# A change to a kernel

A Trainium2 kernel in raw Bass. Each change is traced through the code before it is run; then its result is given, and at the end why.

## The inputs

From the reference program:

~~~python
kernel_name = 'mk_seq_preln_d1_jaxref_r2_f092b4'
_drawn_inputs = setup_inputs
def setup_inputs(seed: int=0):
    np.random.seed(seed)
    _w = jnp.asarray
    def _L0_attn_setup():
        import jax, jax.numpy as jnp
        import numpy as np
        import math
        B, L, D, N = (8, 2048, 512, 16)
        key = jax.random.key(seed)
        k1, k2, k3, k4, k5, k6 = jax.random.split(key, 6)
        return {'x': jax.random.normal(k1, (B, L, D), dtype=jnp.float32), 'delta': jax.random.normal(k2, (D, N, 1), dtype=jnp.float32), 'alpha': jax.random.normal(k3, (D, N, 1), dtype=jnp.float32), 'beta': jax.random.normal(k4, (D, N, 1), dtype=jnp.float32), 'gamma': jax.random.normal(k5, (D, N), dtype=jnp.float32), 'omega': jax.random.normal(k6, (D,), dtype=jnp.float32)}
    _L0_attn_in = _L0_attn_setup()
    def _L0_ffn_setup():
        import jax, jax.numpy as jnp
        import numpy as np
        SL, BS, HS = (1024, 4, 512)
        FF = 2048
        E, RANK, TOPK = (8, 64, 2)
        key = jax.random.key(seed)
        ks = jax.random.split(key, 7)
        s = 0.02
        return {'x': jax.random.normal(ks[0], (SL, BS, HS), jnp.float32), 'expert_weights': jax.random.uniform(ks[1], (SL * BS, TOPK), jnp.float32), 'expert_indices': jax.random.randint(ks[2], (SL * BS, TOPK), 0, E).astype(jnp.int32), 'w1_A': jax.random.normal(ks[3], (E * RANK, HS), jnp.float32) * s, 'w1_B': jax.random.normal(ks[4], (E * RANK, FF), jnp.float32) * s, 'w2_A': jax.random.normal(ks[5], (E * RANK, FF), jnp.float32) * s, 'w2_B': jax.random.normal(ks[6], (E * RANK, HS), jnp.float32) * s}
    _L0_ffn_in = _L0_ffn_setup()
    _d = {'L0_attn_x': _L0_attn_in['x'], 'L0_attn_delta': _L0_attn_in['delta'], 'L0_attn_alpha': _L0_attn_in['alpha'], 'L0_attn_beta': _L0_attn_in['beta'], 'L0_attn_gamma': _L0_attn_in['gamma'], 'L0_attn_omega': _L0_attn_in['omega'], 'L0_ffn_expert_weights': _L0_ffn_in['expert_weights'], 'L0_ffn_expert_indices': _L0_ffn_in['expert_indices'], 'L0_ffn_w1_A': _L0_ffn_in['w1_A'], 'L0_ffn_w1_B': _L0_ffn_in['w1_B'], 'L0_ffn_w2_A': _L0_ffn_in['w2_A'], 'L0_ffn_w2_B': _L0_ffn_in['w2_B']}
    _x0 = _d['L0_attn_x']
    _d['L0_attn_x'] = jax.random.normal(jax.random.fold_in(jax.random.key(seed), 1), (8, 4096, 512), dtype=_x0.dtype)
    del _x0
    return _d
def setup_inputs(seed=0):
    import zlib
    import numpy as np
    out = dict(_drawn_inputs(seed))
    spreads = {}
    factors = {'L0_ffn_expert_weights': 8.0,
     'L0_ffn_w1_A': 8.0,
     'L0_ffn_w1_B': 8.0,
     'L0_ffn_w2_A': 8.0,
     'L0_ffn_w2_B': 8.0}
    for name, (base, spread) in spreads.items():
        noise = np.random.default_rng([zlib.crc32(name.encode()), seed]).standard_normal(out[name].shape)
        drawn = base * np.exp(spread * noise) if base else spread * noise
        out[name] = jnp.asarray(drawn.astype(out[name].dtype))
    for name, factor in factors.items():
        out[name] = (out[name] * factor).astype(out[name].dtype)
    return out
~~~

## The kernel

This version passes the check below. Parts that the changes do not touch are left out, as marked.

~~~python
from contextlib import ExitStack
import concourse.bass as bass
from concourse import mybir
F32 = mybir.dt.float32
I32 = mybir.dt.int32
ALU = mybir.AluOpType
ACT = mybir.ActivationFunctionType
AX_X = mybir.AxisListType.X
P = 128
FAR = 1e36
TINY = 1e-30
EPS = 1e-5
def wait(eng, sem, value):
    if isinstance(value, int) and value <= 0:
        return
    eng.wait_ge(sem, value)
def now(eng, *values):
    for v in values:
        if not isinstance(v, int):
            eng.compute_val(v)
def hold(eng, sem, value, met):
    now(eng, value)
    eng.wait_ge(met, 1)
    wait(eng, sem, value)
def build(nc, x, delta, alpha, beta, gamma, omega, ew, ei, w1a, w1b, w2a, w2b, out, ei_experts=8):
    B, L, D = x.shape
    N = gamma.shape[1]
    CH = L // P
    HB = P // CH
    NH = B // HB
    DG = D // P
    R = B * CH
    UC = P // N
    NU = D // UC
    UT = P // UC
    KD = 2 * UC
    NK = D // KD
    SB = KD // 2
    BT = UT // 2
    NT = NH * DG
    NB = NT * BT
    QB = UC // 2
    CR = 2 * P
# ... lines 44 to 49 stand in the diff
    PR = P // PIECES
    YP = CH // PR
    ZR = P // 4
    assert UC == 8 and NH == 2 and HB * NH == B and NL % LBUF == 0
    E = ei_experts
    RANK = w1a.shape[0] // E
    T = ei.shape[0]
    TK = ei.shape[1]
    FF = w1b.shape[1]
    ER = E * RANK
    KC = D // P
    FC = FF // P
# ... lines 62 to 70 left out
    assert T == L and PIECES % 4 == 0
    assert TK * TT == 2 * NK and TT * 4 == P
# ... lines 73 to 75 left out
    o_rows = out.rearrange("b (c s) d -> s (b c) d", s=P)
    o_tok = out.rearrange("b l d -> (b l) d")
    ctx = ExitStack()
    with ctx:
        def sb(name, shape, dt=F32):
            return ctx.enter_context(nc.sbuf_tensor(name, shape, dt))
        def sem(name):
            return ctx.enter_context(nc.semaphore(name))
        taps_d = nc.dram_tensor("taps_d", [NK, SB, P + ZR, 2], F32).ap()
        decay_d = nc.dram_tensor("decay_d", [NK, P, N, KD], F32).ap()
        y_d = nc.dram_tensor("y_d", [T + 1, D], F32).ap()
        slot_d = nc.dram_tensor("slot_d", [SL, 2], F32).ap()
# ... lines 88 to 94 stand in the diff
        far = sb("far", [P, CR + P])
        half = sb("half", [P, 2])
        carry = sb("carry", [P, 2, (UC + 1) * P])
        chunk_s = sb("chunk_s", [P, 2, P])
        shift_s = sb("shift_s", [P, 2, HB, CH])
        state = sb("state", [P, 2, P])
        mean = sb("mean", [P, R])
        var = sb("var", [P, R])
        rstd = sb("rstd", [P, R])
# ... lines 104 to 115 left out
        zero = xn_row[:, D + 2 * NQ * E:D + 2 * NQ * E + 4 * ZR].rearrange("p (a z) -> p a z", a=2)
        o = D + 2 * NQ * E + 4 * ZR
        slot_init = xn_row[0:NSC, o:o + 2 * P].rearrange("c (p w) -> c p w", w=2)
        assert o + 2 * P <= 2 * UC * P
        loadbuf = xb[:, 1].rearrange("p a b -> p (a b)")[:, D * N:].rearrange("p (k r d) -> p k r d", k=LBUF, r=LR)
        decays = xb[:, 1].rearrange("p a b -> p (a b)")[:, 0:D * N].rearrange("p (k n d) -> p k n d", k=NK, n=N)
# ... lines 122 to 135 left out
        wb_row = wb[:].rearrange("p h s m d -> p (h s m d)")
        w1at = wb_row[:, 0:KC * ER].rearrange("p (c r) -> p c r", c=KC)
        assert KC * ER == SB * 2 * P and FF == SB * 2 * P
        tok_x = wide[:].rearrange("p (k h d) -> p k h d", k=2, h=2)
        turned_taps = wide[0:SB // 2, :].rearrange("p (h k i d) -> p h k i d", h=TB, k=2, d=2)
        taps_in = wide[:].rearrange("p (s m) -> p s m", s=SB)
# ... lines 142 to 145 left out
        w1as = dk[:, 0, :].rearrange("p (c r) -> p c r", c=KC)
# ... lines 147 to 191 left out
        s_par = sem("s_par")
        s_om = sem("s_om")
        s_const = sem("s_const")
        s_prep = sem("s_prep")
        s_tap = sem("s_tap")
        s_own = sem("s_own")
        s_exp = sem("s_exp")
        s_cp = sem("s_cp")
# ... lines 200 to 206 stand in the diff
        s_free = sem("s_free")
        s_load2 = [sem(f"s_load2{k}") for k in range(LR2)]
        s_free2 = sem("s_free2")
# ... lines 210 to 216 stand in the diff
        s_low = sem("s_low")
        s_xn = sem("s_xn")
        s_loc = sem("s_loc")
        s_cs = sem("s_cs")
        s_tr = sem("s_tr")
        s_sh = sem("s_sh")
        s_ca = sem("s_ca")
        s_st = sem("s_st")
        s_pe = sem("s_pe")
        s_ev = sem("s_ev")
        s_out = sem("s_out")
        s_first = sem("s_first")
        s_wl1 = sem("s_wl1")
        s_outb = sem("s_outb")
        s_copy = sem("s_copy")
        s_idx = sem("s_idx")
        s_rt = sem("s_rt")
        s_rp = sem("s_rp")
        s_slot0 = sem("s_slot0")
        s_scat = [sem(f"s_scat{k}") for k in range(SQ)]
        s_sf = sem("s_sf")
        s_slots = sem("s_slots")
        s_wl = sem("s_wl")
# ... lines 240 to 271 left out
        def tile_half(g, i):
            return (i // BT + g) % 2
        xb_row = xb[:].rearrange("p h a b -> p (h a) b")
        def unit_view(eng, g, i, k):
            row = tile_half(g, i) * P
            col = (i % BT) * KD + k * UC
            if not isinstance(i, int):
                row, col = eng.snap(row), eng.snap(col)
            return xb_row[:, bass.ds(row, P), bass.ds(col, UC)]
        def over_tiles(eng, tile, after_rows=None):
# ... lines 282 to 284 left out
            with eng.Fori(2, TT // 2 + 1) as p:
# ... lines 286 to 289 left out
            with eng.Fori(TT // 2 + 1, (NQ - 1) // 2) as p:
# ... lines 291 to 296 left out
        def is_in(q, n):
            return not isinstance(q, int) or q < n
        def expert(eng, q):
            at = q if isinstance(q, int) else eng.snap(q)
            return eng.value_load(t_e[0:1, bass.ds(at, 1)], min_val=0, max_val=E - 1)
        def over_blocks(eng, g, step):
            step(g * NK, True, False)
            with eng.Fori(g * NK + 1, (g + 1) * NK - 1) as i:
                step(i, False, False)
            step((g + 1) * NK - 1, False, True)
        def over_tile_blocks(eng, g, step):
            for t in range(g * DG, (g + 1) * DG):
                step(t * BT, True, False)
                with eng.Fori(t * BT + 1, (t + 1) * BT - 1) as i:
                    step(i, False, False)
                step((t + 1) * BT - 1, False, True)
        def tiles_in(i, g):
            return ((i - g * BT) // BT) * 16 * PIECES
        @block.gpsimd
        def _(pool):
# ... lines 317 to 327 left out
            const(pool.affine_select(out=own[:], in_=own[:], compare_op=ALU.is_ge, fill=0.0,
                                     base=0, pattern=[[-N, UC]], channel_multiplier=1))
            const(pool.affine_select(out=own[:], in_=own[:], compare_op=ALU.is_ge, fill=0.0,
                                     base=N - 1, pattern=[[N, UC]], channel_multiplier=-1))
# ... lines 332 to 335 left out
            const(pool.memset(wb[:, 0, :, :, 0:2 * ZR], 0.0))
            const(pool.memset(near[:], 0.0))
# ... lines 338 to 366 left out
            def keep(n):
                pool.wait_ge(s_load[n % LBUF], 16 * (n // LBUF + 1))
                pool.tensor_copy(xb_row[:, n * LR:(n + 1) * LR, :], loadbuf[:, n % LBUF, :, 0:P]).then_inc(s_keep, 1)
            def send(c):
# ... lines 371 to 374 left out
                pool.indirect_dma_start(
                    out=slot_d, out_offset=bass.IndirectOffsetOnAxis(ap=pos_col[:, c:c + 1], axis=0),
                    in_=row_col[:, 2 * c:2 * c + 2], in_offset=None,
                    bounds_check=SL - 1, oob_is_err=False).then_inc(s_scat[c % SQ], 16)
            def clear(h):
                pool.memset(wb[:, h, :, :, 0:2 * ZR], 0.0).then_inc(s_wz, 1)
            for n in range(NL):
                keep(n)
# ... lines 383 to 395 stand in the diff
                for h in range(2):
                    wait(pool, s_s[2 * (1 - k) + h], 16 * ((q + 1) // 2))
                pool.tensor_copy(pick_s[:, 2 * k:2 * k + 2], slot_s[:, bass.ds(at, 2)]).then_inc(s_pk, 1)
                hold(pool, s_pk, q + 1, s_const)
                for h in range(2):
                    hold(pool, s_ys, 2 * q + h + 1, s_const)
                    pool.indirect_dma_start(
                        out=o_tok[0:T], out_offset=bass.IndirectOffsetOnAxis(ap=pick_s[:, 2 * k + h:2 * k + h + 1], axis=0),
                        in_=route_o[:, 1 - k, h, :], in_offset=None,
                        bounds_check=T - 1, oob_is_err=False, compute_op=ALU.add).then_inc(s_s[2 * k + h], 16)
            def tile_start(i, g):
                return isinstance(i, int) and i % BT == 0 and i != g * NK
            def centres(g):
                def centre(i, first, final):
                    for k in range(2):
                        u = 2 * i + k
                        if k == 0 and tile_start(i, g):
                            place_decays(i)
                        if not (g == 0 and isinstance(i, int) and i < BT):
                            wait(pool, s_x, tiles_in(i, g))
                        wait(pool, s_xn, u - 1)
                        wait(pool, s_st, u - 1)
                        pool.tensor_tensor(cen[:, k, 0:UC // 2].rearrange("p d r -> p r d"),
                                           unit_view(pool, g, i, k)[:, :, 0:UC // 2],
                                           mean[:, g * P:(g + 1) * P][:, :, None].to_broadcast([P, P, UC // 2]),
                                           ALU.subtract).then_inc(s_cen, 1)
                        if g == 1 and first and k == 0:
                            scatter(NQ - 1, 0)
                        if k == 0 and not tile_start(i, g) and not (g == 1 and first):
                            place_decays(i)
                        if g == 0 and first and k == 1:
# ... lines 427 to 437 stand in the diff
            def gather(q, k):
                at = q * 2 if isinstance(q, int) else pool.snap(q * 2)
                wait(pool, s_tt, 2 * (q - 1))
                for h in range(2):
                    wait(pool, s_g[2 * k + h], 16 * (q // 2))
                pool.tensor_copy(pick_g[:, 2 * k:2 * k + 2], slot_g[:, bass.ds(at, 2)]).then_inc(s_pg, 1)
                hold(pool, s_pg, q + 1, s_const)
                for h in range(2):
                    pool.indirect_dma_start(
                        out=tok_x[:, k, h, :], out_offset=None, in_=y_d,
                        in_offset=bass.IndirectOffsetOnAxis(ap=pick_g[:, 2 * k + h:2 * k + h + 1], axis=0),
                        bounds_check=T, oob_is_err=False).then_inc(s_g[2 * k + h], 16)
            def stage_up(q, e):
                col = pool.snap(e * RANK)
                wait(pool, s_a, q)
                pool.tensor_copy(w1as, w1at[:, :, bass.ds(col, RANK)]).then_inc(s_w1, 1)
            def stage_down(q, e, b):
                col = pool.snap(e * RANK)
                wait(pool, s_dn, 4 * (q - 1) + b + 1)
                dst = w2as.rearrange("p (h f) r -> p h f r", h=2)[:, :, 2 * b:2 * b + 2, :]
                src = w2at[:, :, bass.ds(col, RANK)].rearrange("p (h f) r -> p h f r", h=2)[:, :, 2 * b:2 * b + 2, :]
                pool.tensor_copy(dst, src).then_inc(s_w2, 1)
            def tile(q, k, first, rows):
# ... lines 461 to 467 left out
                    pool.wait_ge(s_w1, NQ)
                    clear(0)
                if not first:
                    if isinstance(q, int) and q == 1:
                        pool.wait_ge(s_copy, 64)
                        pool.wait_ge(s_outb, 16 * YP)
                    scatter(q - 1, 1 - k)
                if is_in(q, NQ - 1):
                    for b in range(1, 4):
                        stage_down(q + 1, e, b)
            pool.wait_ge(s_sf, 4)
            pool.wait_ge(s_first, 16 * YP * DG)
            pool.wait_ge(s_yz, 16)
            gather(0, 0)
            gather(1, 1)
            e = expert(pool, 0)
            pool.wait_ge(s_wc, FC)
            for b in range(4):
                stage_down(0, e, b)
            pool.wait_ge(s_wc, FC + KC)
            stage_up(0, e)
            over_tiles(pool, tile)
            pool.wait_ge(s_up, 4 * NQ)
            clear(1)
            place_decays(NK)
            pool.wait_ge(s_dn, 4 * NQ)
            pool.wait_ge(s_dv, 2 * DV_STATS)
            centres(1)
        @block.sync
        def _(sp):
            def piece(g, t, j, per=PR):
                v = ((t + g) % 2) * P + j * per, g * P + j * per, (t % DG) * P
                return [a if isinstance(a, int) else sp.snap(a) for a in v]
            def load_tile(g, t, pieces, stored=None, per=PR):
                for j in pieces:
                    r0, row, d0 = piece(g, t, j, per)
                    if stored is not None:
                        y_done, o_done = stored(j)
                        wait(sp, s_first, y_done)
                        wait(sp, s_out, o_done)
                    sp.dma_start(xb_row[:, bass.ds(r0, per), :], x_rows[:, bass.ds(row, per), bass.ds(d0, P)])\
                      .then_inc(s_x, 16)
            y_rows = y_d[0:T].rearrange("(c s) d -> s c d", s=P)
            def stored(g, t):
                def until(j):
                    if g == 1:
                        return 0, 16 * (PIECES - YP) * (DG - 1) + 16 * PIECES * (t - DG) + 16 * (j + 1)
                    if j < YP:
                        return 16 * YP * t + 16 * (j + 1), 0
                    return 0, 16 * (PIECES - YP) * t + 16 * (j + 1 - YP)
                return until
            def store_tile(g, t, pieces):
                for j in pieces:
                    r0, row, d0 = piece(g, t, j)
                    if g == 0 and j < YP:
                        sp.dma_start(y_rows[:, j * PR:(j + 1) * PR, bass.ds(d0, P)],
                                     xb_row[:, bass.ds(r0, PR), :]).then_inc(s_first, 16)
                    else:
                        sp.dma_start(o_rows[:, bass.ds(row, PR), bass.ds(d0, P)],
                                     xb_row[:, bass.ds(r0, PR), :]).then_inc(s_out, 16)
            for j, a in enumerate((delta, alpha, beta)):
                sp.dma_start(par[:, j, :], a.rearrange("(u d) n o -> u (d n o)", d=UC)).then_inc(s_par, 16)
            sp.dma_start(par[:, 3, :], gamma.rearrange("(u d) n -> u (d n)", d=UC)).then_inc(s_par, 16)
            sp.dma_start(idx[:], ei.rearrange("(p j) k -> p j k", p=P)).then_inc(s_idx, 16)
            sp.dma_start(wgt[:], ew.rearrange("(p j) k -> p j k", p=P)).then_inc(s_idx, 16)
            for k in range(LBUF):
                sp.dma_start(loadbuf[:, k], x_rows[:, k * LR:(k + 1) * LR, :]).then_inc(s_load[k], 16)
            sp.wait_ge(s_const, 1)
            sp.dma_start(om[0:SB // 2], omega.rearrange("(u s d) -> s u d", d=2, s=SB // 2)).then_inc(s_om, 16)
            sp.wait_ge(s_const, NCONST)
            sp.dma_start(slot_d.rearrange("(c p) w -> c p w", p=P), slot_init).then_inc(s_slot0, 16)
            sp.dma_start(y_d[T:T + 1].rearrange("a (p z) -> (a p) z", z=4 * ZR),
                         zero[0:D // (4 * ZR)].rearrange("p a z -> p (a z)")).then_inc(s_yz, 16)
            sp.dma_start(taps_d.rearrange("k s i d -> (k s) i d")[:, P:P + ZR, :]
                         .rearrange("(a p) i d -> p a (i d)", p=P), zero).then_inc(s_tab, 16)
            with sp.Fori(1, NL // LBUF) as q:
                for k in range(LBUF):
                    at = sp.snap(q * (LBUF * LR) + k * LR)
                    read = (q - 1) * LBUF + k + 1
                    now(sp, read)
                    wait(sp, s_free, read)
                    wait(sp, s_keep, read)
# ... lines 550 to 572 stand in the diff
                    for j in range(2 * PIECES * paced // (BT - 1), 2 * PIECES * (paced + 1) // (BT - 1)):
                        if first and 0 <= j < PIECES:
                            load_tile(g, t + 1, [j])
                        elif not first and 0 <= j < PIECES:
                            store_tile(g, t - 1, [j])
                        elif PIECES <= j < 2 * PIECES and not first and not final:
                            load_tile(g, t + 1, [j - PIECES], stored(g, t - 1))
                    if final and g == 0 and b >= BT // 2:
                        if b == BT // 2:
                            sp.wait_ge(s_out, 16 * (PIECES - YP) * t)
                            sp.wait_ge(s_first, 16 * YP * t)
                        j = b - BT // 2
                        sp.dma_start(load2a[:, j, :], w2a[j * P:(j + 1) * P, :]).then_inc(s_wl, 16)
                        if j >= 2:
                            copy_out(j - 2)
            def copy_out(j):
                rows = slice(j * (T // 4), (j + 1) * (T // 4))
                sp.dma_start(o_tok[rows, 0:(DG - 1) * P], y_d[rows, 0:(DG - 1) * P]).then_inc(s_copy, 16)
            def tiles(g):
                t0 = g * DG
                tile(g, t0, True, False)
                with sp.Fori(t0 + 1, t0 + DG - 1) as t:
                    tile(g, t, False, False)
                tile(g, t0 + DG - 1, False, True)
            tiles(0)
            sp.wait_ge(s_xn, 2 * NK)
# ... lines 599 to 602 left out
            sp.wait_ge(s_ev, UT * DG)
            store_tile(0, DG - 1, range(YP))
            def up_load(q, k):
                row = sp.snap(expert(sp, q) * RANK)
                wait(sp, s_up, 4 * (q - 1))
                for h in range(2):
                    sp.dma_start(w1bs[h * RANK:(h + 1) * RANK, k, :],
                                 w1b[bass.ds(row, RANK), h * (FF // 2):(h + 1) * (FF // 2)]).then_inc(s_wu[k], 16)
            def store_last(j):
                r0, row, d0 = piece(0, DG - 1, j)
                sp.dma_start(o_rows[:, row:row + PR, d0:d0 + P], xb_row[:, r0:r0 + PR, :]).then_inc(s_outb, 16)
# ... lines 614 to 622 left out
            for j in range(YP):
                store_last(j)
            for j in (2, 3):
                copy_out(j)
            for j in range(YP, PIECES):
                up_load(2 + j - YP, j % 2)
                sp.wait_ge(s_outb, 16 * j)
                store_last(j)
            with sp.Fori((2 + PIECES - YP) // 2, (NQ - 1) // 2) as p:
                for k in range(2):
# ... lines 633 to 640 stand in the diff
            sp.wait_ge(s_ev, UT * NT)
            store_tile(1, NT - 1, range(PIECES))
            for k in range(2):
                for h in range(2):
                    sp.wait_ge(s_s[2 * k + h], 16 * ((NQ + 1 - k) // 2))
            sp.wait_ge(s_copy, 64)
            sp.wait_ge(s_outb, 16 * PIECES)
            sp.wait_ge(s_out, 16 * (PIECES - YP) * (DG - 1) + 16 * PIECES * DG)
        @block.scalar
        def _(act):
            act.wait_ge(s_par, 64)
            act.activation(par[:, 4, :], par[:, 0, :], ACT.Sigmoid).then_inc(s_prep, 1)
            act.activation(par[:, 5, :], par[:, 1, :], ACT.Sigmoid).then_inc(s_prep, 1)
            act.wait_ge(s_prep, 4)
            act.activation(par[:, 7, :], par[:, 6, :], ACT.Ln).then_inc(s_prep, 1)
            act.wait_ge(s_prep, 11)
            def table(i):
                h = i % 2
                wait(act, s_tap, i - 1)
# ... lines 660 to 662 left out
            def table_copied(i):
# ... lines 664 to 666 left out
                act.activation(turned_taps[:, i % TB].rearrange("p k i d -> p k d i"),
                               ps[0:SB // 2, 4 * h, :].rearrange("p (k d i) -> p k d i", k=2, d=2), ACT.Copy)
                act.activation(decays[:, i].rearrange("p n d -> p d n"),
                               ps[:, 4 * h + 1, 0:2 * P].rearrange("p (d n) -> p d n", n=N), ACT.Copy).then_inc(s_cp, 1)
            def table_out(i):
                act.wait_ge(s_cp, i + 1)
                act.dma_start(decay_d[i].rearrange("s n d -> s (n d)"),
                              decays[:, i].rearrange("p n d -> p (n d)")).then_inc(s_dec, 16)
                act.dma_start(taps_d[i, :, 0:P, :].rearrange("(k s) i d -> s k (i d)", k=2),
                              turned_taps[:, i % TB].rearrange("p k i d -> p k (i d)")).then_inc(s_tapd[i % TB], 16)
            act.wait_ge(s_const, NCONST)
            for i in range(NK):
                table(i)
                if i > 0:
                    table_copied(i - 1)
                if i > 1:
                    table_out(i - 2)
            table_copied(NK - 1)
            table_out(NK - 2)
            table_out(NK - 1)
            act.wait_ge(s_tab, 16)
# ... lines 688 to 704 stand in the diff
                    if not isinstance(i, int):
                        col = act.snap(col)
                    wait(act, s_pe, QB * (u - 1))
                    if first and k == 1 and i == NK:
                        for j in range(2):
                            act.wait_ge(s_s[j], 16 * ((NQ + 1) // 2))
                    act.activation(carry[:, k, 0:CR + P], far[:], ACT.Exp, scale=rate[:, bass.ds(col, 1)])\
                       .then_inc(s_ca, 1)
                    wait(act, s_cs, u + 1)
                    wait(act, s_st, u - 1)
                    act.activation(shift_s[:, k, :, 1:CH],
                                   ps[:, QB * k, 2 * P:3 * P]
                                   .rearrange("p (b c) -> p b c", b=HB)[:, :, 0:CH - 1],
                                   ACT.Copy, scale=coef[:, bass.ds(col, 1)]).then_inc(s_sh, 1)
# ... lines 719 to 733 stand in the diff
            def lower(i, k, h):
                taps = wb[:, h, k * QB:(k + 1) * QB]
                wait(act, s_rev, 2 * i + k + 1)
                act.activation(taps[2 * ZR:P, :, :, 2 * ZR:P], taps[0:2 * ZR, :, :, 0:2 * ZR], ACT.Copy)\
                   .then_inc(s_low, 1)
            def reversed_first(g):
                if g == 1:
                    act.wait_ge(s_wz, 2)
# ... lines 742 to 759 stand in the diff
                    act.wait_ge(s_wt, n + 1)
                    act.activation(dst, ps[:, turn_bank(n), :], ACT.Copy).then_inc(s_wc, 1)
            weights_out(0, FC + KC)
            def turned(q):
                for h in range(2):
                    wait(act, s_tt, 2 * q + h + 1)
                    act.activation(tok_t[:, 2 * h:2 * h + 2, :].rearrange("p c t -> p (c t)"), ps[:, 6 + h, :],
                                   ACT.Copy)\
# ... lines 768 to 773 left out
            def load2(n, i, pair):
                at = P + n
                if not isinstance(n, int):
                    at = act.snap(at)
                if i % 2 == 0:
                    wait(act, s_free2, pair - 1)
                act.dma_start(ring2[:, i], x_rows[:, bass.ds(at, 1), :].rearrange("s r d -> s (r d)"))\
                   .then_inc(s_load2[i], 16)
            def tile(q, k, first, rows):
                for b in range(4):
# ... lines 784 to 791 left out
                    if b == 2 and is_in(q, NQ - 1):
                        turned(q + 1)
                if is_in(q, NQ - 2):
                    deviation(q + 2, k)
                    gelu_table()
            deviation(0, 0)
            turned(0)
            deviation(1, 1)
            gelu_table()
            over_tiles(act, tile, lambda: deviations(1))
# ... lines 802 to 808 stand in the diff
            def row_stats(q):
                for k in range(LBUF):
                    wait(dve, s_load[k], 16 * (q + 1))
                    for r in range(LR):
                        at = q * (LBUF * LR) + k * LR + r
                        if not isinstance(q, int):
                            at = dve.snap(at)
                        ins = dve.bn_stats(stats1[:, bass.ds(at, 1), :].rearrange("p a b -> p (a b)"),
                                           loadbuf[:, k, r, :])
                    ins.then_inc(s_free, 1)
            def row_stats_rest():
                with dve.Fori(2, NL // LBUF) as q:
                    row_stats(q)
                dve.wait_ge(s_free, NL)
            def row_stats2(n, i):
                at = n if isinstance(n, int) else dve.snap(n)
                wait(dve, s_load2[i], 16 * (n // LR2 + 1))
                dve.bn_stats(stats2[:, bass.ds(at, 1), :].rearrange("p a b -> p (a b)"), ring2[:, i, :])
            def keep2(q, i):
                at = P + (q - 1) * LR2 + i
                if not isinstance(q, int):
                    at = dve.snap(at)
                if isinstance(q, int):
                    dve.wait_ge(s_outb, 16 * YP)
                else:
                    dve.wait_ge(s_outb, 16 * ((q - 1) // 2 + 1))
                dve.tensor_copy(xb_row[:, bass.ds(at, 2), :],
# ... lines 836 to 864 left out
            dve.tensor_scalar(par[:, 3, :], par[:, 3, :], (1.0 / N) ** 0.5, None, ALU.mult).then_inc(s_prep, 1)
# ... lines 866 to 936 left out
            def centre(g, i, k):
                u = 2 * i + k
                if not (g == 0 and isinstance(i, int) and i < BT):
                    wait(dve, s_x, tiles_in(i, g))
                wait(dve, s_xn, u - 1)
                dve.tensor_tensor(cen[:, k, UC // 2:].rearrange("p d r -> p r d"),
                                  unit_view(dve, g, i, k)[:, :, UC // 2:],
                                  mean[:, g * P:(g + 1) * P][:, :, None].to_broadcast([P, P, UC // 2]),
                                  ALU.subtract).then_inc(s_cend, 1)
# ... lines 946 to 953 left out
            def add(g, i, k):
                u = 2 * i + k
                view = unit_view(dve, g, i, k)
                wait(dve, s_pe, QB * (u + 1))
                view = view.rearrange("p r (b d) -> p r b d", d=2)
                dve.tensor_tensor(view, view, ps[:, QB * k:QB * k + QB, 0:2 * P]
                                  .rearrange("p b (d r) -> p r b d", d=2), ALU.add).then_inc(s_ev, 1)
            def steps(g, i, begin, end):
                last = isinstance(i, int) and i == (g + 1) * NK - 1
                for k in range(2):
                    u = 2 * i + k
                    if not (end and k == 1):
                        stage(g, i if k == 0 else i + 1, 1 - k)
                    if not end:
                        centre(g, i + 1, k)
                    wait(dve, s_sh, u + 1)
                    wait(dve, s_ca, u + 1)
                    wait(dve, s_pe, QB * (u - 1))
                    dve.tensor_tensor_scan(state[:, k, :], carry[:, k, CR:CR + P],
                                           shift_s[:, k].rearrange("p b c -> p (b c)"), 0.0,
                                           ALU.mult, ALU.add).then_inc(s_st, 1)
                    if not (begin and k == 0):
                        add(g, i if k == 1 else i - 1, 1 - k)
                if end:
                    add(g, i, 1)
                    if not last:
                        centre(g, i + 1, 0)
                        stage(g, i + 1, 0)
                        centre(g, i + 1, 1)
            dve.wait_ge(s_keep, NL)
            centre(0, 0, 0)
            stage(0, 0, 0)
            centre(0, 0, 1)
            over_tile_blocks(dve, 0, lambda i, begin, end: steps(0, i, begin, end))
# ... lines 988 to 1016 left out
            def weigh(q, k, h):
                col = 2 * q + h
                col = col if isinstance(col, int) else dve.snap(col)
                wait(dve, s_s[2 * k + h], 16 * (q // 2))
                wait(dve, s_wo, 2 * (q + 1))
                dve.tensor_scalar(route_o[:, 1 - k, h, :], ps[:, 6 + h, :], slot_w[:, bass.ds(col, 1)], None, ALU.mult)\
                   .then_inc(s_ys, 1)
            def stage_out(q):
                col = dve.snap(expert(dve, q) * D)
                wait(dve, s_wo, 2 * q)
                dve.tensor_copy(w2bs, w2bd[:, bass.ds(col, D)]).then_inc(s_w3, 1)
            def tile(q, k, first, rows):
                if not first:
# ... lines 1030 to 1033 left out
                if not first:
# ... lines 1035 to 1039 left out
                if first:
# ... lines 1041 to 1062 left out
            centre(1, NK, 0)
            for h in range(2):
                weigh(NQ - 1, 0, h)
            stage(1, NK, 0)
            centre(1, NK, 1)
            over_tile_blocks(dve, 1, lambda i, begin, end: steps(1, i, begin, end))
        @block.tensor
        def _(pe):
# ... lines 1071 to 1078 left out
            def table(i):
                h = i % 2
                wait(pe, s_cp, i - 1)
                o = ps[0:SB // 2, 4 * h, :].rearrange("p (k d i) -> p k d i", k=2, d=2)
# ... lines 1083 to 1088 left out
                pe.matmul(o[:, :, :, P - 1], ident[:, 0:SB // 2], om[:, 2 * i:2 * i + 2, :],
# ... lines 1090 to 1094 left out
            for i in range(NK):
                table(i)
            pe.wait_ge(s_cp, NK)
            def chunk(i, k, h):
# ... lines 1099 to 1103 left out
                for d in range(2):
                    for b in range(QB):
                        ins = pe.matmul(ps[b * 2 * N:(b + 1) * 2 * N, QB * k, 2 * P:3 * P],
                                        near[:, h, k * QB + b, d:d + 2, :].rearrange("p z n -> p (z n)"),
# ... lines 1108 to 1110 left out
            def local(i, k, h):
                wait(pe, s_low, 2 * i + k + 1)
                for b in (1, 2, 3, 0):
                    if b == 0:
                        wait(pe, s_sh, 2 * i + k + 1)
                    for d in range(2):
                        ins = pe.matmul(ps[:, QB * k + b, d * P:(d + 1) * P], wb[:, h, k * QB + b, d, :],
# ... lines 1118 to 1120 left out
            def between(i, k):
                u = 2 * i + k
                wait(pe, s_st, u + 1)
                for d in range(2):
                    for b in range(QB):
                        rows = slice(b * 2 * N, (b + 1) * 2 * N)
                        ins = pe.matmul(ps[:, QB * k + b, d * P:(d + 1) * P], carry[rows, k, d * P:(d + 1) * P],
# ... lines 1128 to 1130 left out
            def steps(i, h, begin=False):
                for k in range(2):
                    if isinstance(i, int) and i == NK and k == 1:
                        pe.wait_ge(s_ys, 2 * NQ)
                    chunk(i, k, h)
                    if not (begin and k == 0):
                        between(i if k == 1 else i - 1, 1 - k)
                    local(i, k, h)
            def over_halves(g):
                for t in range(g * DG, (g + 1) * DG):
                    steps(t * BT, 0, True)
                    with pe.Fori(t * BT // 2, (t + 1) * BT // 2 - 1) as p:
                        steps(p * 2 + 1, 1)
                        steps(p * 2 + 2, 0)
                    steps((t + 1) * BT - 1, 1)
                    between((t + 1) * BT - 1, 1)
            over_halves(0)
            def turn_weights(n0, n1):
                for n in range(n0, n1):
                    wait(pe, s_wc, n - 3)
                    for m in range(KC):
                        src = load2a[:, m, n * P:(n + 1) * P] if n < FC \
                            else load1a[:, m, (n - FC) * P:(n - FC + 1) * P]
                        ins = pe.transpose(ps[:, turn_bank(n), m * P:(m + 1) * P], src, ident[:])
                    ins.then_inc(s_wt, 1)
            pe.wait_ge(s_ev, UT * DG - 1)
            pe.wait_ge(s_wl, 16 * KC)
            turn_weights(0, FC)
            pe.wait_ge(s_ev, UT * DG)
# ... lines 1160 to 1218 left out
            def tile(q, k, first, rows):
                up(q, k, 0)
                up(q, k, 1)
                if not first:
# ... lines 1223 to 1257 left out
~~~

## The check

Each version is built for the chip and then run in the instruction-level simulator with its race detector on. The run must end, and the outputs must be finite and agree with the reference within bounds. A version can fail by a data race, a semaphore race, a deadlock, NaN or inf, wrong values, a read of memory that it has not written, or a refusal by the build. The simulator fills memory that was never written with NaN and refuses most reads of bytes that still belong to an earlier tile.

## Change 1, to the kernel above

~~~diff
--- before.py
+++ after.py
@@ -44,6 +44,7 @@
     LR = 4
     LBUF = 4
     TB = 4
+    WB = 4
     NL = P // LR
     LR2 = 4
     PIECES = 16
@@ -88,7 +89,7 @@
         xb = sb("xb", [P, 2, P, P])
         wb = sb("wb", [P, 2, SB, 2, P])
         near = sb("near", [P, 2, SB, 3, N])
-        dk = sb("dk", [P, 2, N * KD])
+        dk = sb("dk", [P, WB, N * KD])
         wide = sb("wide", [P, 2 * UC * P])
         cen = sb("cen", [P, 2, UC, P])
         xn = sb("xn", [P, 2, UC, P])
@@ -200,7 +201,7 @@
         s_tab = sem("s_tab")
         s_dec = sem("s_dec")
         s_tapd = [sem(f"s_tapd{k}") for k in range(TB)]
-        s_dk = sem("s_dk")
+        s_dk = [sem(f"s_dk{k}") for k in range(WB)]
         s_wd = sem("s_wd")
         s_keep = sem("s_keep")
         s_load = [sem(f"s_load{k}") for k in range(LBUF)]
@@ -210,7 +211,7 @@
         s_dv = sem("s_dv")
         s_std = sem("s_std")
         s_x = sem("s_x")
-        s_w = [sem(f"s_wk{k}") for k in range(2)]
+        s_w = [sem(f"s_wk{k}") for k in range(WB)]
         s_cen = sem("s_cen")
         s_cend = sem("s_cend")
         s_rev = sem("s_rev")
@@ -383,13 +384,10 @@
                 if NL // 2 <= n < NL // 2 + SENT:
                     send(n - NL // 2)
             def place_decays(i):
-                h = i % 2
-                if not isinstance(i, int):
-                    h = pool.snap(h)
-                dst = near[:, bass.ds(h, 1)].rearrange("p h s z n -> p (h s) z n")[:, :, 0:3:2, :]
-                src = dk[:, bass.ds(h, 1)].rearrange("p h (n s d) -> p (h s) d n", s=SB, d=2)
+                dst = near[:, i % 2][:, :, 0:3:2, :]
+                src = dk[:, i % WB].rearrange("p (n s d) -> p s d n", s=SB, d=2)
                 wait(pool, s_loc, 2 * (i - 1))
-                wait(pool, s_dk, 16 * (i + 1))
+                wait(pool, s_dk[i % WB], 16 * (i // WB + 1))
                 pool.tensor_copy(dst, src).then_inc(s_wd, 1)
             def scatter(q, k):
                 at = q * 2 if isinstance(q, int) else pool.snap(q * 2)
@@ -427,11 +425,8 @@
                             clear(1)
                         if g == 0 and SENT + u < NSEND:
                             send(SENT + u)
-                if g == 0:
-                    for i in range(NK):
-                        centre(i, i == 0, i == NK - 1)
-                else:
-                    over_tile_blocks(pool, g, lambda i, begin, end: centre(i, isinstance(i, int) and i == NK, end))
+                for i in range(g * NK, (g + 1) * NK):
+                    centre(i, i == g * NK, i == (g + 1) * NK - 1)
             pool.wait_ge(s_keep, NL)
             pool.wait_ge(s_dv, DV_STATS - 1)
             centres(0)
@@ -550,23 +545,21 @@
                     sp.dma_start(loadbuf[:, k], x_rows[:, bass.ds(at, LR), :])\
                         .then_inc(s_load[k], 16)
             sp.wait_ge(s_keep, NL)
-            def load_weights(i, h):
+            def load_weights(i, k):
                 kb = i % NK if isinstance(i, int) else sp.snap(i % NK)
                 row = taps_d[bass.ds(kb, 1)].rearrange("k s i d -> k (s i d)")
                 dec = decay_d[bass.ds(kb, 1)].rearrange("k s n d -> (k s) (n d)")
-                turned, placed = 2 * (i - 1), i - 1
-                kept = 16 * i
-                now(sp, turned, placed, kept)
+                turned, placed = 2 * (i - WB + 1), i - WB + 1
+                now(sp, turned, placed)
                 wait(sp, s_rev, turned)
                 src = bass.AP(row.tensor, row.offset, [[2, ZR], [2 * (P + ZR), SB], [1, 2 * P]])
-                sp.dma_start(taps_in[h * ZR:(h + 1) * ZR], src).then_inc(s_w[h], 16)
+                sp.dma_start(taps_in[k * ZR:(k + 1) * ZR], src).then_inc(s_w[k], 16)
                 wait(sp, s_wd, placed)
-                wait(sp, s_dk, kept)
-                sp.dma_start(dk[:, h, :], dec).then_inc(s_dk, 16)
+                sp.dma_start(dk[:, k, :], dec).then_inc(s_dk[k], 16)
             def tile(g, t, first, final):
                 for b in range(BT):
-                    if not (first and b == 0) and not (final and b == BT - 1):
-                        load_weights(t * BT + b + 1, (b + 1) % 2)
+                    if not (first and b == 0) and not (final and b + WB > BT):
+                        load_weights(t * BT + b + WB - 1, (b + WB - 1) % WB)
                     if b == 0 and not first:
                         wait(sp, s_ev, UT * t)
                     paced = b - 1 if first else b
@@ -633,8 +626,8 @@
                     up_load(p * 2 + k, k)
             up_load(NQ - 1, 0)
             sp.wait_ge(s_a, NQ)
-            load_weights(NK, 0)
-            load_weights(NK + 1, 1)
+            for k in range(WB):
+                load_weights(NK + k, k)
             sp.wait_ge(s_dv, 2 * DV_STATS)
             sp.wait_ge(s_wo, 2 * NQ)
             tiles(1)
@@ -688,17 +681,17 @@
             for k in range(TB):
                 act.wait_ge(s_tapd[k], 16 * (NK // TB))
             act.wait_ge(s_dec, 16 * NK)
-            for h in range(2):
-                row = taps_d[h:h + 1].rearrange("k s i d -> k (s i d)")
+            for k in range(WB):
+                row = taps_d[k:k + 1].rearrange("k s i d -> k (s i d)")
                 src = bass.AP(row.tensor, row.offset, [[2, ZR], [2 * (P + ZR), SB], [1, 2 * P]])
-                wait(act, s_dk, 16 * h)
-                act.dma_start(taps_in[h * ZR:(h + 1) * ZR], src).then_inc(s_w[h], 16)
-                act.dma_start(dk[:, h, :], decay_d[h:h + 1].rearrange("k s n d -> (k s) (n d)")).then_inc(s_dk, 16)
+                act.dma_start(taps_in[k * ZR:(k + 1) * ZR], src).then_inc(s_w[k], 16)
+                act.dma_start(dk[:, k, :], decay_d[k:k + 1].rearrange("k s n d -> (k s) (n d)")).then_inc(s_dk[k], 16)
             def deviations(g):
                 act.wait_ge(s_dv, (g + 1) * DV_STATS - 1)
                 act.activation(rstd[:, g * P:(g + 1) * P], var[:, g * P:(g + 1) * P], ACT.Sqrt,
                                bias=eps[:, 0:1]).then_inc(s_std, 1)
-            def steps(i, h, first, final):
+            def steps(i, m, first, final):
+                h = m % 2
                 for k in range(2):
                     u = 2 * i + k
                     col = 2 * (i % NK) + k
@@ -719,15 +712,15 @@
                     if first and k == 0:
                         act.wait_ge(s_wz, 1 if i == 0 else 3)
                     if not final:
-                        reverse(i + 1, k, 1 - h)
+                        reverse(i + 1, k, (m + 1) % WB)
                     if k == 0:
                         lower(i, 1, h)
                     elif not final:
                         lower(i + 1, 0, 1 - h)
-            def reverse(i, k, h):
-                dst = wb[:, h, k * QB:(k + 1) * QB]
-                src = taps_in[h * ZR:(h + 1) * ZR, k * QB:(k + 1) * QB].rearrange("p s (m d) -> p s d m", d=2)[:, :, :, ::-1]
-                wait(act, s_w[h], 16 * (i // 2 + 1))
+            def reverse(i, k, m):
+                dst = wb[:, m % 2, k * QB:(k + 1) * QB]
+                src = taps_in[m * ZR:(m + 1) * ZR, k * QB:(k + 1) * QB].rearrange("p s (m d) -> p s d m", d=2)[:, :, :, ::-1]
+                wait(act, s_w[m], 16 * (i // WB + 1))
                 wait(act, s_loc, 2 * (i - 1))
                 act.activation(dst[0:ZR], src, ACT.Copy)
                 act.activation(dst[ZR:2 * ZR, :, :, ZR:P], src[:, :, :, 0:P - ZR], ACT.Copy).then_inc(s_rev, 1)
@@ -742,18 +735,19 @@
                 for k in range(2):
                     reverse(g * NK, k, 0)
                 lower(g * NK, 0, 0)
-            def over_parities(g):
+            def over_quarters(g):
                 steps(g * NK, 0, True, False)
-                with act.Fori(g * NK // 2, (g + 1) * NK // 2 - 1) as p:
-                    steps(p * 2 + 1, 1, False, False)
-                    steps(p * 2 + 2, 0, False, False)
-                steps((g + 1) * NK - 1, 1, False, True)
+                with act.Fori(g * NK // WB, (g + 1) * NK // WB - 1) as p:
+                    for m in range(1, WB + 1):
+                        steps(p * WB + m, m % WB, False, False)
+                for m in range(1, WB):
+                    steps((g + 1) * NK - WB + m, m, False, m == WB - 1)
             reversed_first(0)
             act.activation(spare[:, 1:2], eps[:], ACT.Sqrt)
             deviations(0)
             act.activation(spare[:, 2:3], eps[:], ACT.Exp)
             act.wait_ge(s_rt, NROUTE)
-            over_parities(0)
+            over_quarters(0)
             def weights_out(n0, n1):
                 for n in range(n0, n1):
                     dst = w2at[:, n, :] if n < FC else w1at[:, n - FC, :]
@@ -802,7 +796,7 @@
             reversed_first(1)
             for h in range(2):
                 act.wait_ge(s_s[2 + h], 16 * (NQ // 2))
-            over_parities(1)
+            over_quarters(1)
         @block.vector
         def _(dve):
             stats1 = wb_row[:, KC * ER:KC * ER + 6 * P].rearrange("p (r f) -> p r f", f=6)
~~~

### Trace

1. Hunks in order.
- `WB = 4`: a new slot count.
- `dk` grows from `[P, 2, 256]` to `[P, 4, 256]`.
- `s_dk` becomes four semaphores, and `s_w` goes from two to four.
- `place_decays` indexes `near` by `i % 2` and `dk` by `i % WB`, and waits on the slot's semaphore.
- `centres` is fully unrolled for both passes.
- `load_weights(i, k)`: the distances use `WB` and the `kept` wait is gone. `tile` loads `b + WB - 1` ahead.
- The reload before `tiles(1)` covers four blocks.
- The scalar queue's opening loads cover four slots.
- `steps`/`reverse` take slot `m`, and `over_parities` becomes `over_quarters`.

2. Sizes: L=4096, D=512, N=16 give CH=32, UC=8, KD=16, NK=32, SB=8, BT=8, DG=4, QB=4, ZR=32, YP=4. `dk` adds 2*256*4 = 2048 bytes per partition. Several allocations are in left-out lines, so no total can be formed. `taps_in` is `wide` as `[128, 8, 256]`. Slot 3 is partitions 96..127, so four slots of 32 fill it exactly and nothing goes out of bounds.

3. Does every block get loaded once, in the right slot? The scalar queue loads 0..3. In `tile` with t=0, `first` skips b=0; b=1..7 load 4..10. t=1 loads 11..18 and t=2 loads 19..26. t=3 is final and skips `b + WB > BT`, so b=0..4 load 27..31. The slot `(b + 3) % 4` equals `i % 4`, because t*8 is a multiple of 4. Pass 1: 32..35 come from `load_weights(NK + k, k)`, then b=1 loads 36, and the last is 56+4+3 = 63. The sequence is complete.

4. Semaphore values. Block i waits for `s_dk[i % WB]` at `16 * (i // WB + 1)`. Block 5 is the second load of slot 1, so 32. Block 31 is the eighth load of slot 3, so 128. Block 32 is the ninth load of slot 0, so 144. `s_w[m]` has the same formula and the same loads. Every count agrees.

5. Can a load overwrite a slot still being read? Slot i%4 last held block i-4. `turned = 2 * (i - WB + 1)` is 2(i-3). `s_rev` rises once per `reverse(j, k)`, so this means both halves of block i-4 are reversed: 2 for i=4, 56 for i=31, 64 for i=35. `placed` is i-3, so `place_decays(i-4)` is done: 1 for i=4, 28 for i=31. Both equal the exact reader counts.

6. What did the removed `wait(sp, s_dk, kept)` protect? One shared `s_dk` needed the previous DMA landed before the next increment. The Trainium skill's DMA page warns that two DMAs in flight on one semaphore can fill each other's count, and asks for one semaphore per slot. With four semaphores, the next load of slot k is issued after `s_wd`, raised by a copy that waited for that slot's full count. `s_w[k]` is closed likewise through `s_rev`. The scalar queue's dropped `16 * h` wait needs no successor, since each opening load has its own semaphore. No two loads share one in flight.

7. Did `kept` or the old distance also order something else? Old load at (t, b) was block 8t+b+1, with waits 2(8t+b) and 8t+b. The new block is 8t+b+3, whose waits are again 2(8t+b) and 8t+b. The pacing is identical. At t=0, b=1, `load_tile` of tile 1 overwrites `xb[:, 1]`, where `decays` and `loadbuf` lie. The preceding load still waits `s_rev >= 2`, and `reverse(0, ...)` is queued after `act.wait_ge(s_dec, 16 * NK)`; `s_keep` is waited earlier and `s_wd >= 1` comes after the statistics wait. That ordering stands.

8. The final tile of pass 0 has lost its loads at b=5 and b=6, so the sync queue runs ahead there. It then issues `load2a` and `copy_out`. Stores of tile 2 are all issued by b=3: `32*3//7` = 13 up to `32*4//7` = 18. At b=4 it waits `s_out >= 16*12*3` and `s_first >= 16*4*3`, the full counts of tiles 0..2. `copy_out` reads columns 0..383 of `y_d`, covered by that `s_first` wait. Those explicit waits suffice, not the removed pacing.

9. Scalar loop: `steps(0, 0)` handles block 0. p=0..6 with m=1..4 gives 4p+m = 1..28. The tail gives 29, 30, 31, with final only at m=3. For pass 1, p=8..14 gives 33..60, then 61..63. Slot passed to `reverse(i + 1, ...)` is `(m + 1) % WB`: at the loop's m=4 the argument is 0, so 1, and block 4p+5 is slot 1. Half `h = m % 2` matches i%2, and `reverse` writes `wb[:, m % 2]`, matching `lower(i + 1, 0, 1 - h)`. Symbolic `(i + 1) // WB` resembles the old `// 2`. Eight column snaps per body are fewer than the sync body's piece snaps.

10. New operands. The scalar engine reads 32 partitions starting at 64 or 96 and writes partitions 0 or 32, one partition step and in-row free steps. `place_decays` has dst `[128, 8, 2, 16]` and src `"p (n s d) -> p s d n"` also `[128, 8, 2, 16]`. Both are plain SBUF operands for the pool engine, and i is an int everywhere now, so `near[:, i % 2]` is static.

11. Unrolled `centres(1)`: block 32 is `first`, so it scatters and skips placement, which `place_decays(NK)` already did. 40, 48 and 56 are tile starts and place before the subtract, as before. `tiles_in(32, 1)` = 3*256, unchanged. Each of 33..63 is placed once.

12. Is the newly used part of `wide`, partitions 64..127, safe against `tok_x`? The first gather waits `s_first >= 16 * YP * DG`, reached after the sync queue's `s_ev >= UT * DG`, so all reversals of pass 0 are over. The reload waits `s_a >= NQ`, and `tok_x` spans all partitions, so its readers end together. Early on, `turned_taps` uses only partitions 0..3, drained before the opening loads by `s_tapd`. Any other alias of `wide` is in left-out lines.

13. `w1as` is `dk[:, 0, :]`: its overwrite by block 32 stays behind `s_a >= NQ`. Blocks 34 and 35 go to fresh slots. Does the reload of block 35 deadlock? It needs `s_rev` 64 and `s_wd` 32, both complete from pass 0, before `place_decays(NK)`. No cycle arises.

14. Nothing printed fails. The riskiest new access is the deeper reload of `taps_in` slots on partitions 64..127 without the old `kept` wait; `turned` at 2(i-3) and per-slot semaphores close it. Left over are the unseen SBUF total and unseen aliases. The forecast is a pass.

Verdict before the run: it passes the check (chance of passing: 85 in 100).

### Result

The version failed with a semaphore race.

~~~text
SemaphoreRace: SP (I-11384) waits for semaphore $151 s_first >= 16, which can be met by SP (I-2109) (incremented it to 16) and also by SP (I-2148) (incremented it to 64): on hardware the wait may pass after either.
~~~

## Trying a fix

SP's wait is for 16 on `s_first`; I-2109 raises it to 16 and I-2148 to 64. In tile t=1, b=0 issues stores 0..3, which reach 16, 32, 48, 64 with no wait between. At b=3 the load of piece 0 waits for 16. The deleted `wait(sp, s_dk, kept)` had made SP wait for a weight load issued at b=2, behind those stores; likely this put their increments before the wait. Now `turned` and `placed` reach only block 10, loaded at t=0, b=7. The four stores may therefore mix their increments. Unless something else orders their increments, the wait must count every increment in flight. All 16 stores precede the first load, so whole-tile counts work without relying on other DMAs. The `s_out` prefix waits in both passes have the same slip.

~~~diff
--- before.py
+++ after.py
@@ -507,8 +507,8 @@
                 def until(j):
                     if g == 1:
-                        return 0, 16 * (PIECES - YP) * (DG - 1) + 16 * PIECES * (t - DG) + 16 * (j + 1)
+                        return 0, 16 * (PIECES - YP) * (DG - 1) + 16 * PIECES * (t - DG + 1)
                     if j < YP:
-                        return 16 * YP * t + 16 * (j + 1), 0
-                    return 0, 16 * (PIECES - YP) * t + 16 * (j + 1 - YP)
+                        return 16 * YP * (t + 1), 0
+                    return 0, 16 * (PIECES - YP) * (t + 1)
                 return until
             def store_tile(g, t, pieces):
~~~

Each load waits for exactly the counts of all stores issued so far: 64 and 192 at t=1, 128 and 384 at t=2, 832 on `s_out` at t=5. The next tile's stores follow those waits in program order, so no uncounted increment competes. Nothing waits for an unissued store, so no deadlock arises, and no space is added. The remaining risk is another ordering, in a left-out line, that also rested on `kept`. Chance of passing: 86 in 100.

The patched version passed the check.

The run confirms that whole-tile counts pass; the patched version was not run on a chip. The patch cures the fault and keeps the deeper prefetch. It gives up piece-by-piece overlap: piece 0's reload now waits for all stores on its semaphore. "Each load waits for exactly the counts of all stores" is too wide: in pass 0 pieces 0..3 wait on `s_first` alone, the rest on `s_out`. The `s_out` hunks were not tested alone.

## Why change 1 failed

The rule comes from the Trainium skill's DMA page: DMAs in flight on one semaphore can fill each other's count, so a partial count cannot show which store finished unless something else orders their increments. Before the change, `placed` = 11 at b=3 also rested on a load issued after the stores, block 10's at b=1. On a chip the wait could pass while store 0 is still under way. Within one ring the reload's write comes after store 0's read. Not run.

The trace in hindsight. Step 6 asked what `wait(sp, s_dk, kept)` protected, but tested only the `s_dk` and `s_w` increments and concluded "No two loads share one in flight". It never asked about the stores on the same queue. Step 7 compared wait values and concluded "The pacing is identical". The values are equal, but the load that each value proves landed is now issued two blocks earlier.

Evaluating `stored(0, 0)(0)` gives 16 for `s_first` while four stores share it, and no printed wait before the reload then covers a DMA issued after them. The warning cited in step 6 applied directly to `s_first`. Step 8 looked only at the full-count waits of the final tile, which any order of completions meets alike; the partial counts in `until(j)`, which the patched version replaces by whole-tile counts, were never visited. Step 14's "Nothing printed fails" was therefore false: `store_tile`, `until(j)` and the new load distance are all printed, and its closing argument again covered only the weight slots.

To carry over. When a change deepens a prefetch or drops a wait on a DMA, list every partial-count wait on a semaphore shared by several DMAs of that queue. For each, check what had ordered its increments, such as the completion of a DMA issued after them, and whether that order still holds.
